# A change to a kernel

A Trainium2 kernel in raw Bass. Each change is traced through the code before it is run; then its result is given, and at the end why.

## The inputs

From the reference program:

~~~python
kernel_name = 'mk_lm_tower_d4_tok_ids256_r4_7a4506'
~~~

The reference program's inputs, by name, type and shape:

~~~text
x: int32 [64, 256]
itok_BS_0_255: int32 [64, 256]
itok_BS_0_511: int32 [64, 256]
itok_BS_0_127: int32 [64, 256]
itok_BS_0_63: int32 [64, 256]
itok_BS_0_3: int32 [64, 256]
L0_tok_E_et: float32 [64, 16]
L0_tok_E_fc: float32 [64, 16]
L0_tok_E_sc: float32 [128, 16]
L0_tok_E_of: float32 [128, 16]
L0_tok_E_tt: float32 [64, 16]
L0_tok_E_rc: float32 [4, 16]
L0_tok_W: float32 [64, 96]
L0_tok_b: float32 [64]
L0_tok_gamma: float32 [64]
L0_tok_beta: float32 [64]
L0_attn_Wq: float32 [64, 64]
L0_attn_Wk: float32 [64, 64]
L0_ffn_gamma: float32 [64]
L0_ffn_beta: float32 [64]
L0_ffn_Wr: float32 [64, 8]
L0_ffn_br: float32 [8]
L0_ffn_W1: float32 [8, 64, 128]
L0_ffn_b1: float32 [8, 128]
L0_ffn_W2: float32 [8, 128, 64]
L0_ffn_b2: float32 [8, 64]
L1_attn_w_qkv: float32 [64, 192]
L1_attn_b_qkv: float32 [192]
L1_attn_w_proj: float32 [64, 64]
L1_attn_b_proj: float32 [64]
L1_ffn_Wr: float32 [64, 8]
L1_ffn_br: float32 [8]
L1_ffn_W1: float32 [8, 64, 128]
L1_ffn_b1: float32 [8, 128]
L1_ffn_W2: float32 [8, 128, 64]
L1_ffn_b2: float32 [8, 64]
L1_ffn_gamma: float32 [64]
L1_ffn_beta: float32 [64]
L2_attn_WQ: float32 [64, 512]
L2_attn_WK: float32 [64, 512]
L2_attn_WV: float32 [64, 512]
L2_attn_Wout: float32 [512, 64]
L2_attn_bout: float32 [64]
L2_ffn_W_gat: float32 [64, 16]
L2_ffn_att_src: float32 [4, 4]
L2_ffn_att_dst: float32 [4, 4]
L2_ffn_b_gat: float32 [16]
L2_ffn_ln_gamma: float32 [16]
L2_ffn_ln_beta: float32 [16]
L2_ffn_W1: float32 [4, 64, 128]
L2_ffn_b1: float32 [4, 128]
L2_ffn_W2: float32 [4, 128, 64]
L2_ffn_b2: float32 [4, 64]
L2_ffn_edge_index: int32 [2, 262144]
L3_attn_w_qkv: float32 [64, 192]
L3_attn_w_proj: float32 [64, 64]
L3_attn_b_proj: float32 [64]
L3_attn_slopes: float32 [8]
L3_ffn_gate_w: float32 [64, 16]
L3_ffn_gate_b: float32 [16]
L3_ffn_w1: float32 [16, 64, 128]
L3_ffn_w2: float32 [16, 64, 128]
L3_ffn_w3: float32 [16, 128, 64]
~~~

## The kernel

This version passes the check below. Parts that the changes do not touch are left out, as marked.

~~~python
from contextlib import ExitStack
import concourse.bass as bass
from concourse import mybir
F32 = mybir.dt.float32
BF16 = mybir.dt.bfloat16
I32 = mybir.dt.int32
ACT = mybir.ActivationFunctionType
ALU = mybir.AluOpType
AX = mybir.AxisListType
ds = bass.ds
P = 128
D = 64
B, S = 64, 256
TOKENS = B * S
TILES = TOKENS // P
TPB = S // P
BIG = 1e30
def bc(ap, axis, n):
    shape = list(ap.shape)
    shape.insert(axis, n)
    return ap.unsqueeze(axis).broadcast_to(shape)
# ... lines 22 to 24 left out
def chain(eng, sem, i=0, per=0, base=0):
    n = [0]
    def link(ins):
        n[0] += 1
        ins.then_inc(sem, 1)
        eng.wait_ge(sem, base + i * per + n[0])
    link.count = n
    return link
# ... lines 33 to 39 left out
    def sb(self, name, shape, dt=F32):
        return self.ctx.enter_context(self.nc.sbuf_tensor(f"{self.name}_{name}", shape, dt))
    def ps(self, name, shape, dt=F32):
        return self.ctx.enter_context(self.nc.psum_tensor(f"{self.name}_{name}", shape, dt))
    def sem(self, name):
        s = self.nc.alloc_semaphore(f"{self.name}_{name}")
        self.sems.append(s)
        return s
# ... lines 48 to 55 left out
        made = st.sem("made")
        with nc.Block() as block:
            @block.vector
            def _(v):
                nc.vector.memset(g.XT[D:P, :], 0.0)
# ... lines 61 to 73 left out
def embed(nc, g, ids, tables, W, b):
# ... lines 75 to 85 left out
    with Stage(nc, "embed") as st:
# ... lines 87 to 91 left out
        scale = st.sb("scale", [D, 1])
# ... lines 93 to 102 left out
        bias = st.sb("bias", [P, D])
# ... lines 104 to 106 left out
        cleared, loaded, own = st.sem("cleared"), st.sem("loaded"), st.sem("vec_own")
# ... lines 108 to 115 left out
        with nc.Block() as block:
            @block.sync
            def _(sp):
                sp.dma_start(w[:], W).then_inc(loaded, 16)
                sp.dma_start(bias[:], b.partition_broadcast(P)).then_inc(loaded, 16)
                sp.wait_ge(cleared, 1)
                for n, grp in enumerate(groups):
                    for m, k in enumerate(grp):
                        sp.dma_start(eg[64 * m:64 * m + V[k], n, EMB * k:EMB * (k + 1)], tables[k]).then_inc(loaded, 16)
            @block.gpsimd
            def _(pool):
# ... lines 127 to 130 left out
                def then(ins):
                    nonlocal done
                    ins.then_inc(sel_ready, 1)
                    done += 1
                    pool.wait_ge(sel_ready, done)
                for n, grp in enumerate(groups):
                    for m in range(2):
                        half = sel[:, n, 64 * m:64 * m + 64]
                        k = grp[m] if len(grp) == 2 else grp[0]
                        then(nc.gpsimd.affine_select(out=half, in_=half, compare_op=ALU.is_equal, fill=0.0, base=-k,
                                                     pattern=[[0, 64]], channel_multiplier=1))
# ... lines 142 to 156 left out
            def _(v):
# ... lines 158 to 190 left out
                def collect(i):
                    v.wait_ge(z_full, i + 1)
                    to = g.H[:, 4 * i:4 * i + 4, :].rearrange("p (b t) d -> p b t d", b=2)
# ... lines 194 to 208 left out
            def _(pe):
# ... lines 210 to 212 left out
                nc.tensor.transpose(prep[0:KD, 0:D], wq[:], g.ident[0:D, 0:D]).then_inc(pe_prep, 1)
                pe.wait_ge(loaded, 16 * SMALL)
                pe.wait_ge(prep_read, 1)
                for n in range(NG):
                    t = nc.tensor.transpose(prep[0:KD, n * P:(n + 1) * P], eg[:, n, :], g.ident[:])
# ... lines 218 to 234 left out
                for i in range(NI):
                    if i + 1 < NI:
                        spread_ids(i + 1)
                    pe.wait_ge(hot_full, 2 * (i + 1))
                    if i >= 2:
                        pe.wait_ge(z_read, i - 1)
                    for j in range(4):
                        to = z[i % 2][:, j // 2, (j % 2) * 3 * D:(j % 2 + 1) * 3 * D]
                        for n in range(NG):
# ... lines 244 to 250 stand in the diff
    with Stage(nc, name) as st:
        xn = st.sb("xn", [P, 2, HT, D])
        stats = st.sb("stats", [P, TILES, 6])
        mean, var, std, rstd, gap = (st.sb(n, [P, TILES]) for n in ("mean", "var", "std", "rstd", "gap"))
        if gamma is not None:
            gam, bet = st.sb("gamma", [P, D]), st.sb("beta", [P, D])
        if transposed:
            pt = [st.ps(f"pt{k}", [P, HT // 2 * P]) for k in range(2)]
        params, own = st.sem("params"), st.sem("vec_own")
        var_ready, std_ready = st.sem("var_ready"), st.sem("std_ready")
        normed, turned, evacuated, kept = (st.sem(n) for n in ("normed", "turned", "evacuated", "kept"))
        copies = keep is not None and transposed
        doubled_in = st.sem("doubled_in")
        with nc.Block() as block:
            if doubled:
                @block.sync
                def _(sp):
                    for c in range(2 * NI):
                        sp.wait_ge(evacuated, 4 + 2 * (c + 1))
                        s = slice(c * HT * P, (c + 1) * HT * P)
                        sp.dma_start(g.XT[D:P, s], g.XT[0:D, s]).then_inc(doubled_in, 16)
                    sp.wait_ge(doubled_in, 16 * 2 * NI)
            if gamma is not None:
                @block.sync
                def _(sp):
                    sp.dma_start(gam[:], gamma.partition_broadcast(P)).then_inc(params, 16)
                    sp.dma_start(bet[:], beta.partition_broadcast(P)).then_inc(params, 16)
            @block.vector
            def _(v):
                vec = nc.vector
                link = chain(v, own)
                for t in range(TILES):
                    m = vec.bn_stats(stats[:, t, :], src[:, t, :])
# ... lines 284 to 287 left out
                link(vec.tensor_tensor(gap[:], even, odd, ALU.subtract))
                vec.tensor_scalar(mean[:], mean[:], 0.5, None, ALU.mult)
                link(vec.tensor_tensor(gap[:], gap[:], gap[:], ALU.mult))
                vec.scalar_tensor_tensor(var[:], gap[:], N2 / 2, var[:], ALU.mult, ALU.add).then_inc(var_ready, 1)
                v.wait_ge(std_ready, 1)
                link(vec.reciprocal(rstd[:], std[:]))
                if gamma is not None:
                    v.wait_ge(params, 32)
                base = link.count[0]
                steps = [lambda to, x, s: vec.tensor_tensor(to, x, bc(mean[:, s], 2, D), ALU.subtract),
                         lambda to, x, s: vec.tensor_tensor(to, x, bc(rstd[:, s], 2, D), ALU.mult)]
# ... lines 299 to 305 stand in the diff
                to_keep = None if transposed else g.H if add is not None else keep
                with v.Fori(0, NI) as i:
                    for n, step in enumerate(steps):
                        last = n == len(steps) - 1
                        for k in range(2):
                            s = ds((i * 2 + k) * HT, HT)
                            if n == 0:
                                if transposed:
                                    v.wait_ge(turned, 2 * i + k + 1)
                                if copies:
                                    v.wait_ge(kept, 2 * i + k + 1)
                            else:
                                v.wait_ge(own, base + i * 2 * (len(steps) - 1) + 2 * (n - 1) + k + 1)
                            to = to_keep[:, s, :] if last and to_keep is not None else xn[:, k]
                            m = step(to, src[:, s, :] if n == 0 else xn[:, k], s)
                            m.then_inc(normed if last else own, 1)
                    if not transposed:
                        v.wait_ge(normed, 2 * i + 2)
            @block.scalar
            def _(act):
                act.wait_ge(var_ready, 1)
                nc.scalar.activation(std[:], var[:], ACT.Sqrt, bias=g.eps[:], scale=1.0 / D).then_inc(std_ready, 1)
                if transposed:
# ... lines 329 to 331 left out
                    with act.Fori(0, NI) as i:
                        for k in range(2):
                            if copies:
                                act.wait_ge(normed, 2 * i + k + 1)
                                nc.scalar.copy(keep[:, ds((i * 2 + k) * HT, HT), :], xn[:, k]).then_inc(kept, 1)
                            act.wait_ge(turned, 2 * i + k + 3)
                            if packed:
                                nc.scalar.copy(g.XT[:, ds((i * 2 + k) * (HT // 2) * P, HT // 2 * P)], pt[k][:]).then_inc(evacuated, 2)
                                continue
                            xt = g.XT[0:D, ds((i * 2 + k) * HT * P, HT * P)].rearrange("d (m two q) -> d m two q", two=2, q=P)
                            for odd in range(2):
                                nc.scalar.copy(xt[:, :, odd, :], pt[k][D * odd:D * odd + D, :].rearrange("d (m q) -> d m q", q=P)).then_inc(evacuated, 1)
            if transposed:
                @block.tensor
                def _(pe):
                    pe.sem_inc(turned, 2)
                    with pe.Fori(0, NI) as i:
                        for k in range(2):
                            pe.wait_ge(normed, 2 * i + k + 1)
# ... lines 351 to 355 left out
def top2_steps(nc, v, link, st, L, G, E, hot, tmp):
# ... lines 357 to 359 left out
    made = st.sem("rev_made")
# ... lines 361 to 388 left out
def route(nc, g, name, Wr, br, E, probs=False):
    with Stage(nc, name) as st:
# ... lines 391 to 393 left out
        bias = st.sb("bias", [P, E])
# ... lines 395 to 398 left out
        loaded, own, part_full = st.sem("loaded"), st.sem("vec_own"), st.sem("part_full")
        if probs:
            rsum, mx = st.sb("rsum", [P, TILES]), st.sb("mx", [P, TILES])
# ... lines 402 to 407 left out
            def _(sp):
                sp.dma_start(w[0:D, :], Wr).then_inc(loaded, 16)
                sp.dma_start(w[D:P, :], Wr).then_inc(loaded, 16)
                sp.dma_start(bias[:], br.partition_broadcast(P)).then_inc(loaded, 16)
# ... lines 412 to 444 left out
            def _(pool):
                parts["pool"](pool)
                gates.gpsimd()
            @block.scalar
            def _(act):
                if probs:
                    act.wait_ge(shifted, 1)
                    nc.scalar.activation(L, L, ACT.Exp).then_inc(exped, 1)
                else:
                    parts["act"](act)
                gates.scalar(act)
class GateSplit:
# ... lines 457 to 465 left out
    def vector(self, eng, link, G):
        v, E = self.nc.vector, self.E
        hi, mid, lo = (self.g3[:, :, n * E:(n + 1) * E] for n in range(3))
# ... lines 469 to 491 left out
    made = st.sem("rev_made")
# ... lines 493 to 513 left out
def experts(nc, g, name, W1, W2, b1=None, b2=None, Wg=None, target=None):
    E, _, F = W1.shape
    U = 512
    NB = TOKENS // (2 * U)
# ... lines 518 to 520 left out
    halves = [slice(0, D), slice(D, P)]
# ... lines 522 to 532 left out
        hp = [st.ps(f"hp{s}", [F, 2, U]) for s in range(SLOTS)]
# ... lines 534 to 537 left out
        loaded, cleared, picked, own = st.sem("loaded"), st.sem("cleared"), st.sem("picked"), st.sem("vec_own")
# ... lines 539 to 667 left out
                def add(i):
                    v.wait_ge(y_turned, i + 1)
                    h = target[:, 8 * i:8 * i + 8, :].rearrange("p t d -> p (t d)")
                    nc.vector.tensor_tensor(h, h, yt[:], ALU.add).then_inc(y_added, 1)
# ... lines 672 to 687 left out
    def sb(name, shape, dt=F32):
        return ctx.enter_context(nc.sbuf_tensor(name, shape, dt))
    g.H = sb("H", [P, TILES, D])
    g.X = sb("X", [P, TILES, D])
    g.XT = sb("XT", [P, TOKENS])
    g.GT = sb("GT", [P, TOKENS], BF16)
    g.ident, g.ones = sb("ident", [P, P]), sb("ones", [P, P])
    g.identb = sb("identb", [P, P], BF16)
    g.eps, g.lane = sb("eps", [P, 1]), sb("lane", [P, 1])
# ... lines 697 to 703 left out
            def _(sp):
                for q in range(4):
                    t = slice(q * TILES // 4, (q + 1) * TILES // 4)
                    sp.dma_start(o[:, t, :], g.H[:, t, :]).then_inc(stored, 16)
                sp.wait_ge(stored, 64)
def attn0(nc, g, I):
    layernorm(nc, g, "ln_a0", g.H, keep=g.X, transposed=True)
    scale = D ** -0.5
# ... lines 712 to 715 left out
        prob = st.sb("prob", [P, 2, TPB, S])
        probT = st.sb("probT", [P, 2, TPB, S])
        mx, nm, rs, rr = (st.sb(n, [P, 2, TPB]) for n in ("mx", "nm", "rs", "rr"))
# ... lines 719 to 728 left out
            def _(sp):
                sp.dma_start(wq[:], I["L0_attn_Wq"]).then_inc(loaded, 16)
                sp.dma_start(wk[:], I["L0_attn_Wk"]).then_inc(loaded, 16)
# ... lines 732 to 805 left out
def attn2(nc, g, I):
    layernorm(nc, g, "ln_ac", g.H, transposed=True, doubled=True)
    HEADS = 8
    HP = HEADS // 2
    NB = 4
    scale = float((D / HEADS) ** -0.5)
    halves = [slice(0, D), slice(D, P)]
    with Stage(nc, "attc") as st:
# ... lines 814 to 826 left out
        mx, nm, rs, lnv, r = (st.sb(n, [P, 2, 2, HP, TPB]) for n in ("mx", "nm", "rs", "lnv", "r"))
        rT = st.sb("rT", [2 * HEADS, 2, P])
        prob = spare[:, 4096:4096 + 2 * 2 * TPB * S].rearrange("p (k n a s) -> p k n a s", k=2, n=2, a=TPB)
# ... lines 830 to 843 left out
        rows_in = [st.sem(f"rows_in{k}") for k in range(2)]
        def x(b, half):
            return g.XT[half, b * S:(b + 1) * S]
        with nc.Block() as block:
# ... lines 848 to 860 left out
            def _(pool):
                nc.gpsimd.memset(bout[:], 0.0).then_inc(pool_made, 1)
                pool.wait_ge(pool_made, 1)
                nc.gpsimd.tensor_copy(pair_sum[0:D, :], g.ident[0:D, 0:D]).then_inc(pool_made, 1)
                pool.wait_ge(pool_made, 2)
                nc.gpsimd.tensor_copy(pair_sum[D:P, :], g.ident[D:P, D:P]).then_inc(pool_made, 1)
            @block.tensor
            def _(pe):
# ... lines 869 to 897 left out
                def values(b):
                    if b:
                        pe.wait_ge(summed, 4 * (b - 1) + 3)
                    for j, half in enumerate(halves):
                        m = nc.tensor.matmul(sc[1][:, j, :], x(b, half)[:, j * P:(j + 1) * P], Bm[half, :], start=True, stop=True)
                    m.then_inc(x_full, 1)
                def scores(b, hp):
# ... lines 905 to 921 left out
                def turned_scores(b, hp):
# ... lines 923 to 931 left out
                def weigh(b, hp):
# ... lines 933 to 940 left out
                def turn_back(b):
# ... lines 942 to 957 left out
                for i in range(-2, B + 1):
                    for hp in range(HP):
# ... lines 960 to 967 left out
                        if hp == 1:
                            if i + 3 < B:
                                queries(i + 3)
                            if 0 <= i - 1 < B:
                                turn_back(i - 1)
                        if hp == 2 and 0 <= i + 1 < B:
                            turn_rows(i + 1)
                        if hp == 3 and i + 3 < B:
                            values(i + 3)
            @block.scalar
            def _(act):
                nc.scalar.preload_act_table_set("natural_log_exp_and_others")
                for n, w in enumerate(("WQ", "WK", "WV")):
                    act.wait_ge(w_turned, n + 1)
                    nc.scalar.copy(wT[w].rearrange("d h c -> d (h c)"), tx[0:D, 0:HEADS * D]).then_inc(w_moved, 1)
                def exps(b, hp):
                    act.wait_ge(max_ready, 4 * b + hp + 1)
                    if 4 * b + hp >= 2:
                        act.wait_ge(totaled, 4 * b + hp - 1)
                    for n in range(2):
                        for a in range(TPB):
                            m = nc.scalar.activation(prob[:, hp % 2, n, a, :], sc[(0, 1, 1, 0)[hp]][:, n, a * S:(a + 1) * S], ACT.Exp,
                                                     bias=nm[:, b % 2, n, hp, a:a + 1], scale=scale)
# ... lines 991 to 996 left out
                def turned_exps(b, hp):
                    act.wait_ge(st_full, 4 * b + hp + 1)
                    if 4 * b + hp >= 2:
                        act.wait_ge(pv_done, 4 * b + hp - 1)
                    nc.scalar.activation(probT[:, hp % 2].rearrange("p n j s -> p n (j s)"), sct[:], ACT.Exp,
                                         scale=scale).then_inc(probT_ready, 1)
                def move_o(b):
                    act.wait_ge(pv_done, 4 * b + 4)
                    if b >= 2:
                        act.wait_ge(o_turned, b - 1)
                    nc.scalar.activation(o[:, b % 2, :], op[:, 0:S], ACT.Identity, bias=bout[:]).then_inc(o_moved, 1)
                act.wait_ge(loaded, 80)
                for i in range(-2, B + 1):
# ... lines 1010 to 1019 stand in the diff
            def _(v):
                vec = nc.vector
                link = chain(v, own)
                vec.tensor_copy(less[:, 0:D], g.ident[0:D, 0:D])
                link(vec.tensor_copy(less[:, D:P], g.ident[0:D, 0:D]))
                link(vec.tensor_scalar(less[0:1, :], less[0:1, :], -1.0, None, ALU.add))
                v.wait_ge(ab_made, 1)
                link(vec.tensor_copy(raw[:, 0, :], sc[0][0:D, 0, :]))
                heads = raw[:, 0, :].rearrange("p (h d) -> p h d", d=D)
                link(vec.tensor_copy(lnv[0:D, 0].rearrange("p n h a -> p (n h a)")[:, 0:HEADS], heads[:, :, 0]))
                vec.tensor_tensor(heads, heads, bc(lnv[0:D, 0].rearrange("p n h a -> p (n h a)")[:, 0:HEADS], 2, D),
                                  ALU.subtract).then_inc(ab_moved, 1)
                v.wait_ge(ab_made, 2)
                vec.tensor_copy(raw[:, 1, :], sc[1][0:D, 0, :]).then_inc(ab_moved, 1)
                for n, t in enumerate((A, Bm)):
                    v.wait_ge(ab_spread, n + 1)
                    vec.tensor_copy(t[:], sc[n][:, 1, :]).then_inc(ab_ready, 1)
                def move_queries(b):
                    v.wait_ge(t_full, b + 1)
                    vec.tensor_copy(tT[:, b % NB].rearrange("p h s -> p (h s)"), sc[0][:].rearrange("p b c -> p (b c)")).then_inc(t_moved, 1)
                def move_values(b):
                    v.wait_ge(x_full, b + 1)
                    vec.tensor_copy(xB[:, b % NB], sc[1][:]).then_inc(x_moved, 1)
                def maxima(b, hp):
                    v.wait_ge(s_full, 4 * b + hp + 1)
                    best = mx[:, b % 2, :, hp, :]
                    link(vec.tensor_reduce(best, sc[(0, 1, 1, 0)[hp]][:].rearrange("p n (a s) -> p n a s", s=S), AX.X, ALU.max))
                    vec.tensor_scalar(nm[:, b % 2, :, hp, :], best, -scale, None, ALU.mult).then_inc(max_ready, 1)
                def totals(b, hp):
                    v.wait_ge(summed, 4 * b + hp + 1)
                    vec.reduce_sum(rs[:, b % 2, :, hp, :], prob[:, hp % 2], AX.X).then_inc(totaled, 1)
                def shift(b):
                    v.wait_ge(ln_ready, b + 1)
                    vec.scalar_tensor_tensor(r[:, b % 2], lnv[:, b % 2], -1.0 / scale, mx[:, b % 2], ALU.mult,
                                             ALU.subtract).then_inc(r_ready, 1)
                def move_rows(b):
                    v.wait_ge(r_turned, b + 1)
                    if b >= 2:
                        v.wait_ge(rows_in[b % 2], 32 * (b // 2))
                    vec.tensor_copy(rT[:, b % 2, :], rp).then_inc(r_moved, 1)
                def add(b):
                    v.wait_ge(o_turned, b + 1)
                    h = g.H[:, b * TPB:(b + 1) * TPB, :].rearrange("p a d -> p (a d)")
                    vec.tensor_tensor(h, h, ott, ALU.add).then_inc(h_added, 1)
# ... lines 1064 to 1083 left out
def narrow_attention(nc, g, name, w_qkv, w_proj, b_proj, b_qkv=None, slopes=None, neighbours=31):
    layernorm(nc, g, "ln_" + name, g.H, transposed=True)
    HEADS, DH = 8, D // 8
    linear = slopes is not None
    scale = DH ** -0.5
    def cols(u):
        return slice(u * P, (u + 1) * P) if linear else slice(u, S, 2)
    with Stage(nc, name) as st:
        wqk, wkv, wp = st.sb("wqk", [P, P]), st.sb("wkv", [P, P]), st.sb("wp", [P, D])
        bp = st.sb("bp", [P, D])
# ... lines 1094 to 1118 left out
        else:
            mask = st.sb("mask", [P, 4, P], BF16)
            maskf = st.sb("maskf", [P, P])
            prob = st.sb("prob", [P, 2, HEADS, P])
            bq, bk, bv = st.sb("bq", [D, 1]), st.sb("bk", [D, 1]), st.sb("bv", [P, D])
            mx, nm, rs, rr = (st.sb(n, [P, 2, HEADS]) for n in ("mx", "nm", "rs", "rr"))
# ... lines 1125 to 1133 left out
        else:
            max_ready, normed, turned, maxed, inverted = (
                st.sem(n) for n in ("max_ready", "normed", "turned", "maxed", "inverted"))
# ... lines 1137 to 1150 left out
        with nc.Block() as block:
# ... lines 1152 to 1169 left out
            def _(pool):
                n = [0]
                def then(ins):
                    n[0] += 1
                    ins.then_inc(built, 1)
                    pool.wait_ge(built, n[0])
                pool.wait_ge(cleared, NCLEAR)
                for t, pat, mul in ((headsf[:], [[-DH, HEADS], [1, D]], 0), (headsp[:], [[-DH, HEADS]], 1)):
                    then(nc.gpsimd.affine_select(out=t, in_=t, compare_op=ALU.is_ge, fill=0.0, base=0, pattern=pat,
                                                 channel_multiplier=mul))
                    then(nc.gpsimd.affine_select(out=t, in_=t, compare_op=ALU.is_ge, fill=0.0, base=DH - 1,
                                                 pattern=[[-a, c] for a, c in pat], channel_multiplier=-mul))
# ... lines 1182 to 1266 left out
                def project(b, k):
                    pe.wait_ge(o_moved, 2 * b + 2 + 2)
                    for a in range(TPB):
                        m = nc.tensor.matmul(pp[:, a, :], oT[:, k, a * P:(a + 1) * P], wp[:], start=True, stop=True)
                    m.then_inc(proj_done, 1)
# ... lines 1272 to 1302 left out
            def _(act):
# ... lines 1304 to 1325 left out
                def exps(b, u):
                    act.wait_ge(max_ready, 2 * b + u + 1)
                    act.wait_ge(turned, 2 * b + u + 1)
                    for h in range(HEADS):
                        m = nc.scalar.activation(prob[:, u, h, :], sp_[u][:, h, :], ACT.Exp, bias=nm[:, u, h:h + 1],
                                                 scale=scale, accum_out=rs[:, u, h:h + 1])
# ... lines 1332 to 1362 left out
            def _(v):
# ... lines 1364 to 1389 left out
                def maxima(b, u):
                    v.wait_ge(s_full, 2 * b + u + 1 + 4)
                    nc.vector.tensor_reduce(mx[:, u], sp_[u][:], AX.X, ALU.max).then_inc(maxed, 1)
                    v.wait_ge(maxed, 2 * b + u + 1)
                    nc.vector.tensor_scalar(nm[:, u], mx[:, u], -scale, None, ALU.mult).then_inc(max_ready, 1)
                def normalize(b, u):
                    v.wait_ge(s_read, 2 * b + u + 1 + 2)
                    nc.vector.reciprocal(rr[:, u], rs[:, u]).then_inc(inverted, 1)
                    v.wait_ge(inverted, 2 * b + u + 1)
                    nc.vector.tensor_tensor(prob[:, u], prob[:, u], bc(rr[:, u], 2, P), ALU.mult).then_inc(normed, 1)
# ... lines 1400 to 1415 left out
                def mask_queries(b, k):
# ... lines 1417 to 1420 left out
                    if linear:
                        v.wait_ge(pv_done, 2 * b + 2)
                        nc.vector.tensor_tensor(qd[0:D, k, :], q_s[0:D, k, P:S], qdec_t[0:D], ALU.mult).then_inc(qd_ready, 1)
                def decayed(b, u):
                    v.wait_ge(s_full, 2 * b + u + 1 + 4)
                    v.wait_ge(pv_done, 2 * b + u + 3)
                    nc.vector.tensor_tensor(weights[:, u], sp_[u][:], decay[:], ALU.mult).then_inc(w_ready, 1)
                def take_state(b):
                    v.wait_ge(state_full, b + 1)
                    v.wait_ge(pv_done, 2 * b + 4)
                    nc.vector.tensor_tensor(state[0:D].rearrange("p (h d) -> p h d", h=HEADS),
                                            stp.rearrange("p (h d) -> p h d", h=HEADS), bc(headsp[0:D], 2, DH),
                                            ALU.mult).then_inc(state_ready, 1)
                def add(b):
                    v.wait_ge(proj_done, b + 1 + 2)
                    nc.vector.tensor_tensor(out[:], pp, bc(bp[:], 1, TPB), ALU.add).then_inc(added, 1)
                    v.wait_ge(added, b + 2)
                    h = g.H[:, ds(b * TPB, TPB), :]
                    nc.vector.tensor_tensor(h, h, out[:], ALU.add).then_inc(own, 1)
                def sequence(b, k, first=False, last=False):
# ... lines 1441 to 1444 left out
                    else:
                        normalize(b, 0)
                        maxima(b, 1)
# ... lines 1448 to 1452 left out
                    else:
                        normalize(b, 1)
                        if not last:
                            maxima(b + 1, 0)
                        if not first:
                            add(b - 1)
                        if last:
                            v.wait_ge(own, B - 1)
                            add(b)
                take_v(0, 0)
                mask_queries(0, 0)
                if not linear:
# ... lines 1465 to 1472 stand in the diff
def route_sequences(nc, g, name, Wr, br, E):
    capacity = float(-(-TOKENS * 5 // (4 * E)))
    with Stage(nc, name) as st:
        w, bias = st.sb("w", [P, E]), st.sb("bias", [B, E])
        mean = st.sb("mean", [P, B])
        rw, load, hot, tmp, gt = (st.sb(n, [B, 1, E]) for n in ("rw", "load", "hot", "tmp", "gt"))
        mx, rs = st.sb("mx", [B, 1]), st.sb("rs", [B, 1])
        diag = st.sb("diag", [B, B, E])
        G = st.sb("G", [P, TILES, E])
        rest = st.sb("rest", [P, TILES, E])
        small = st.ps("small", [P, 2, E])
        spread = st.ps("spread", [P, B, E])
        loaded, own = st.sem("loaded"), st.sem("vec_own")
# ... lines 1486 to 1488 left out
        with nc.Block() as block:
            parts = {}
            @block.sync
            def _(sp):
                sp.dma_start(w[0:D, :], Wr).then_inc(loaded, 16)
                sp.dma_start(w[D:P, :], Wr).then_inc(loaded, 16)
                sp.dma_start(bias[:], br.partition_broadcast(B)).then_inc(loaded, 16)
# ... lines 1496 to 1506 left out
            def _(v):
                link = chain(v, own)
                def softmax(turn):
                    link(nc.vector.tensor_reduce(mx[:], rw[:], AX.XY, ALU.max))
                    nc.vector.tensor_scalar(rw[:], rw[:], mx[:], None, ALU.subtract).then_inc(shifted, 1)
# ... lines 1512 to 1515 left out
                nc.vector.tensor_scalar(mean[:], mean[:], 1.0 / S, None, ALU.mult).then_inc(mean_ready, 1)
# ... lines 1517 to 1535 left out
            def _(pool):
                parts["pool"](pool)
                gates.gpsimd()
            @block.scalar
            def _(act):
                for turn in range(2):
                    act.wait_ge(shifted, turn + 1)
                    nc.scalar.activation(rw[:], rw[:], ACT.Exp).then_inc(exped, 1)
                parts["act"](act)
                gates.scalar(act)
# ... lines 1546 to 1550 left out
EDGES = 262144
ROW = EDGES // P
# ... lines 1553 to 1555 left out
def sort_edges(nc, g, keys, edges):
    NB = ROW // P
# ... lines 1558 to 1560 left out
    with Stage(nc, "sort") as st:
# ... lines 1562 to 1577 left out
        loaded, own, ready, turned, flipped, copied = (
            st.sem(n) for n in ("loaded", "vec_own", "ready", "turned", "flipped", "copied"))
        def halves(buf, half):
            s = buf.rearrange("p (n two h) -> p n two h", two=2, h=half)
            return s[:, :, 0, :], s[:, :, 1, :]
        with nc.Block() as block:
            @block.sync
            def _(sp):
                rows = edges.rearrange("two (p f) -> two p f", p=P)
                sp.dma_start(bufs[0].bitcast(I32), rows[0]).then_inc(loaded, 16)
                sp.dma_start(dst[:], rows[1]).then_inc(loaded, 16)
# ... lines 1589 to 1611 left out
            def _(v):
# ... lines 1613 to 1617 left out
                def step(src, half, mirrored=False, done=None, second=None):
# ... lines 1619 to 1625 left out
                    last = nc.vector.tensor_tensor(high, a, b, ALU.max)
# ... lines 1627 to 1664 left out
TAB = CH + HEADS2
ST = 2 * HEADS2 + CH
class Gat:
    def __init__(self, nc, g, ctx):
        def sb(name, shape, dt=F32):
            return ctx.enter_context(nc.sbuf_tensor("gat_" + name, shape, dt))
        flat = g.X[:].rearrange("p t d -> p (t d)")
        self.keys, self.dst, self.src_row, self.keep = (flat[:, n * ROW:(n + 1) * ROW] for n in range(4))
        self.start_row, self.end_row = (sb(n, [P, TILES], I32) for n in ("start_row", "end_row"))
        self.first_row = sb("first_row", [P, 1], I32)
# ... lines 1675 to 1679 left out
        self.t_starts = nc.dram_tensor("gat_starts", [EDGES + TOKENS, HEADS2], F32).ap()
# ... lines 1681 to 1688 left out
def locate_runs(nc, g, q):
    COLS = 16
# ... lines 1691 to 1693 left out
        lane = st.sb("iota", [P, COLS, P], BF16)
# ... lines 1695 to 1702 left out
        own, made, values_ready, spread_ready, hot_ready, counted, passed, copied, summed, ends_ready, ends_out = (
            st.sem(n) for n in ("vec_own", "made", "values_ready", "spread_ready", "hot_ready", "counted", "pe_passed",
                                "copied", "summed", "ends_ready", "ends_out"))
# ... lines 1706 to 1744 left out
            def _(sp):
                sp.wait_ge(ends_ready, 1)
                with nc.allow_non_contiguous_dma(reason="two columns, turned"):
                    sp.dma_start(q.t_edge_dst.rearrange("two p -> p two"), ends[:]).then_inc(ends_out, 16)
                sp.wait_ge(ends_out, 16)
# ... lines 1750 to 1810 left out
        hp = st.ps("h", [P, 2, TILES // 2, CH])
        own, loaded, cleared, full, tabled, out, zeroed, scattered, gathered, firsts_out = (
            st.sem(n) for n in ("vec_own", "loaded", "cleared", "full", "tabled", "out", "zeroed", "scattered",
                                "gathered", "firsts_out"))
# ... lines 1815 to 1838 left out
            def _(pe):
                pe.wait_ge(loaded, 64)
                for t in range(TILES):
                    half, c = slice(D * (t % 2), D * (t % 2) + D), t // 2
                    m = nc.tensor.matmul(hp[:, t % 2, c, :], g.XT[half, c * P:(c + 1) * P], w[half, :], start=True, stop=True)
                m.then_inc(full, 1)
# ... lines 1845 to 1881 left out
class RunningSoftmax:
# ... lines 1883 to 1888 left out
    def maxima(self, v, link, out, before, e, keep):
        C = self.C
# ... lines 1891 to 1898 left out
    def sums(self, v, link, out, before, keep, values, weights=None):
        C = self.C
# ... lines 1901 to 1917 left out
def edge_softmax(nc, g, q):
    C = 64
# ... lines 1920 to 1922 left out
        rows = flat[:, 0:2 * C * TAB].rearrange("p (k c r) -> p k c r", k=2, r=TAB)
        starts = st.sb("starts", [P, 2, C, HEADS2])
        idx, keep = st.sb("idx", [P, 2, C], I32), st.sb("keep", [P, 2, C])
# ... lines 1926 to 1929 left out
        own, idx_ready, rows_used, passed, diff_ready, exped, state_ready, starts_used = (
            st.sem(n) for n in ("vec_own", "idx_ready", "rows_used", "pool_passed", "diff_ready", "exped",
                                "state_ready", "starts_used"))
# ... lines 1933 to 1960 left out
            def _(act):
                with act.Fori(0, NI) as i:
                    for k in range(2):
                        act.wait_ge(diff_ready, 2 * i + k + 1)
                        nc.scalar.activation(soft.diff[:], soft.diff[:], ACT.Exp).then_inc(exped, 1)
# ... lines 1966 to 2024 left out
        loaded, moved, own, diff_ready, exped, done, first_in, weighed, merged_ready, stored = (
            st.sem(n) for n in ("loaded", "moved", "vec_own", "diff_ready", "exped", "done", "first_in",
                                "weighed", "merged_ready", "stored"))
# ... lines 2028 to 2042 left out
            def _(pool):
                at = bass.IndirectOffsetOnAxis(ap=q.first_end[:], axis=0)
                nc.gpsimd.indirect_dma_start(out=first[:], out_offset=None, in_=q.t_state, in_offset=at).then_inc(first_in, 16)
                pool.wait_ge(merged_ready, 1)
                pool.wait_ge(first_in, 16)
                nc.gpsimd.indirect_dma_start(out=q.t_state, out_offset=at, in_=merged[:], in_offset=None).then_inc(stored, 16)
                pool.wait_ge(stored, 16)
            @block.scalar
            def _(act):
                act.wait_ge(diff_ready, 1)
                nc.scalar.activation(soft.diff[:], soft.diff[:], ACT.Exp).then_inc(exped, 1)
                act.wait_ge(diff_ready, 2)
                nc.scalar.activation(weight[:], weight[:], ACT.Exp).then_inc(weighed, 1)
# ... lines 2056 to 2093 left out
    GROUPS = 4
# ... lines 2095 to 2105 left out
        own, loaded, diff_ready, exped, var_ready, std_ready = (
            st.sem(n) for n in ("vec_own", "loaded", "diff_ready", "exped", "var_ready", "std_ready"))
# ... lines 2108 to 2112 left out
            def _(sp):
                for n, t in enumerate((b_gat, gamma, beta)):
                    sp.dma_start(params[:, n, :], t.partition_broadcast(P)).then_inc(loaded, 16)
# ... lines 2116 to 2167 left out
            def _(pool):
                for t in range(TILES):
                    nc.gpsimd.indirect_dma_start(
                        out=run[:, t, :], out_offset=None, in_=q.t_state,
                        in_offset=bass.IndirectOffsetOnAxis(ap=q.end_row[:, t:t + 1], axis=0)).then_inc(gathered[t // GT], 16)
                parts["pool"](pool)
                gates.gpsimd()
            @block.tensor
            def _(pe):
                gates.tensor(pe)
# ... lines 2178 to 2236 left out
~~~

## The check

Each version is built for the chip and then run in the instruction-level simulator with its race detector on. The run must end, and the outputs must be finite and agree with the reference within bounds. A version can fail by a data race, a semaphore race, a deadlock, NaN or inf, wrong values, a read of memory that it has not written, or a refusal by the build. The simulator fills memory that was never written with NaN and refuses most reads of bytes that still belong to an earlier tile.

## Change 1, to the kernel above

~~~diff
--- before.py
+++ after.py
@@ -244,7 +244,7 @@
                             t = nc.tensor.matmul(to, hot[:, i % 2, n, j * P:(j + 1) * P],
                                                  parts[:, n].rearrange("p s d -> p (s d)"), start=n == 0, stop=n == NG - 1)
                     t.then_inc(z_full, 1)
-def layernorm(nc, g, name, src, gamma=None, beta=None, keep=None, transposed=False, add=None, packed=False, doubled=False):
+def layernorm(nc, g, name, src, gamma=None, beta=None, keep=None, transposed=False, add=None, packed=False, doubled=False, constant=False):
     HT = 16
     NI = TILES // (2 * HT)
     N2 = D // 2
@@ -299,7 +299,7 @@
                 if gamma is not None:
                     steps += [lambda to, x, s: vec.tensor_tensor(to, x, bc(gam[:], 1, HT), ALU.mult),
                               lambda to, x, s: vec.tensor_tensor(to, x, bc(bet[:], 1, HT), ALU.add)]
-                if doubled:
+                if doubled or constant:
                     steps += [lambda to, x, s: vec.memset(to[:, :, 0], 1.0)]
                 if add is not None:
                     steps += [lambda to, x, s: vec.tensor_tensor(to, x, add[:, s, :], ALU.add)]
@@ -1010,10 +1010,10 @@
                     for hp in range(HP):
                         if hp == 1 and 0 <= i + 1 < B:
                             logs(i + 1)
+                        if 0 <= i < B:
+                            turned_exps(i, hp)
                         if i + 2 < B:
                             exps(i + 2, hp)
-                        if 0 <= i < B:
-                            turned_exps(i, hp)
                         if hp == 0 and 0 <= i - 1 < B:
                             move_o(i - 1)
             @block.vector
@@ -1465,8 +1465,245 @@
                     maxima(0, 0)
                 pipeline(v, sequence)
 def attn1(nc, g, I):
-    narrow_attention(nc, g, "attb", I["L1_attn_w_qkv"], I["L1_attn_w_proj"], I["L1_attn_b_proj"],
-                     b_qkv=I["L1_attn_b_qkv"])
+    layernorm(nc, g, "ln_attb", g.H, transposed=True, packed=True, constant=True)
+    HEADS, DH, NEIGHBOURS = 8, 8, 31
+    SETS, GROUPS, ROWS = 2, 4, 32
+    NB = 4
+    scale = float(DH ** -0.5)
+    halves = [slice(0, D), slice(D, P)]
+    lanes = [slice(ROWS * c, ROWS * c + ROWS) for c in range(GROUPS)]
+    with Stage(nc, "attb") as st:
+        w, first_row, bias = st.sb("w", [P, 3 * D]), st.sb("first_row", [P, 3 * D]), st.sb("bias", [P, 3 * D])
+        is_first = st.sb("is_first", [P, 1])
+        wide = st.sb("wide", [P, 2, SETS, P])
+        wp, bp = st.sb("wp", [P, D]), st.sb("bp", [P, D])
+        minus = st.sb("minus", [P, P])
+        maskf, mask = st.sb("maskf", [P, P]), st.sb("mask", [P, 4, P], BF16)
+        ident4 = st.sb("ident4", [P, 4, P], BF16)
+        q, k = st.sb("q", [P, NB, SETS, S]), st.sb("k", [P, NB, SETS, S])
+        vx = st.sb("vx", [P, NB, 2, HEADS, DH + 1])
+        prob = st.sb("prob", [P, GROUPS, 2, SETS, P])
+        mx = st.sb("mx", [P, 2, 2, SETS, GROUPS])
+        rows = st.sb("rows", [HEADS, 2, S])
+        inv = st.sb("inv", [P, 2, HEADS])
+        o = st.sb("o", [P, 2, HEADS, DH])
+        oz = st.sb("oz", [P, 2, S])
+        r1, r2 = st.ps("r1", [P, GROUPS, 512]), st.ps("r2", [P, GROUPS, 512])
+        scores_p = r1[:].rearrange("p c (u s k) -> p c u s k", u=2, s=SETS)
+        turned_p = r2[:].rearrange("p c (u s k) -> p c u s k", u=2, s=SETS)
+        qk_p = r1[:, 0:2, :].rearrange("p a (w s j) -> p a w s j", w=2, s=SETS)
+        v_p = r1[:, 2, 0:2 * D].rearrange("p (u d) -> p u d", u=2)
+        rows_p = r1[0:HEADS, 2, S:2 * S].rearrange("h (u j) -> h u j", u=2)
+        add_p = r1[:, 2, 2 * D:2 * D + TPB * D]
+        ot_p = r1[:, 3, 0:P]
+        o_p = r2[:, 0, 0:2 * HEADS * (DH + 1)].rearrange("p (u h c) -> p u h c", u=2, h=HEADS)
+        names = ("loaded", "made", "own", "ready", "biased", "qk_full", "qk_moved", "misc_full", "misc_read", "rows_ready",
+                 "s_full", "max_ready", "st_full", "prob_ready", "o_full", "normed", "inverted", "ot_full", "ot_moved")
+        (loaded, made, own, ready, biased, qk_full, qk_moved, misc_full, misc_read, rows_ready,
+         s_full, max_ready, st_full, prob_ready, o_full, normed, inverted, ot_full, ot_moved) = (st.sem(n) for n in names)
+        rows_in = [st.sem(f"rows_in{n}") for n in range(2)]
+        with nc.Block() as block:
+            @block.sync
+            def _(sp):
+                w_qkv = I["L1_attn_w_qkv"]
+                for half in halves:
+                    sp.dma_start(w[half, :], w_qkv).then_inc(loaded, 16)
+                    sp.dma_start(wp[half, :], I["L1_attn_w_proj"]).then_inc(loaded, 16)
+                sp.dma_start(first_row[:], w_qkv[0].partition_broadcast(P)).then_inc(loaded, 16)
+                sp.dma_start(bias[:], I["L1_attn_b_qkv"].partition_broadcast(P)).then_inc(loaded, 16)
+                sp.dma_start(bp[:], I["L1_attn_b_proj"].partition_broadcast(P)).then_inc(loaded, 16)
+                for b in range(B):
+                    sp.wait_ge(rows_ready, b + 1)
+                    for s in range(SETS):
+                        sp.dma_start(q[DH:P:ROWS, b % NB, s, :], rows[GROUPS * s:GROUPS * s + GROUPS, b % 2, :]).then_inc(rows_in[b % 2], 16)
+            @block.gpsimd
+            def _(pool):
+                n = [0]
+                def then(ins):
+                    n[0] += 1
+                    ins.then_inc(made, 1)
+                    pool.wait_ge(made, n[0])
+                then(nc.gpsimd.memset(maskf[:], 0.0))
+                r, short = NEIGHBOURS // 2, P - NEIGHBOURS
+                lo, hi = maskf[:, 0:short], maskf[:, NEIGHBOURS:P]
+                then(nc.gpsimd.affine_select(out=lo, in_=lo, compare_op=ALU.is_ge, fill=-BIG, base=r,
+                                             pattern=[[1, short]], channel_multiplier=-1))
+                then(nc.gpsimd.affine_select(out=hi, in_=hi, compare_op=ALU.is_ge, fill=-BIG, base=r - NEIGHBOURS,
+                                             pattern=[[-1, short]], channel_multiplier=1))
+                then(nc.gpsimd.tensor_copy(mask[:], bc(maskf[:], 1, 4)))
+                then(nc.gpsimd.tensor_copy(ident4[:], bc(g.identb[:], 1, 4)))
+                then(nc.gpsimd.tensor_scalar(minus[:], g.ident[:], -1.0, None, ALU.mult))
+                then(nc.gpsimd.memset(vx[:], 1.0))
+                then(nc.gpsimd.memset(oz[:], 0.0))
+                pool.wait_ge(loaded, 112)
+                for c in range(8):
+                    h = g.H[:, 16 * c:16 * c + 16, :]
+                    nc.gpsimd.tensor_tensor(h, h, bc(bp[:], 1, 16), ALU.add).then_inc(biased, 1)
+            @block.tensor
+            def _(pe):
+                pe.wait_ge(loaded, 112)
+                pe.wait_ge(made, 8)
+                pe.wait_ge(ready, 2)
+                def half_x(b, a):
+                    return g.XT[halves[a], b * P:(b + 1) * P]
+                def project(b):
+                    for which in range(2):
+                        for s in range(SETS):
+                            for a in range(TPB):
+                                m = nc.tensor.matmul(qk_p[:, a, which, s, :], wide[halves[a], which, s, :], half_x(b, a),
+                                                     start=True, stop=True)
+                    m.then_inc(qk_full, 1)
+                def values(b):
+                    for u in range(2):
+                        for a in range(TPB):
+                            m = nc.tensor.matmul(v_p[halves[a], u, :], half_x(b, a)[:, u:P:2], w[halves[a], 2 * D:3 * D],
+                                                 start=True, stop=True)
+                    return m
+                def turn_maxima(b):
+                    for u in range(2):
+                        m = nc.tensor.matmul(rows_p[:, u, :], mx[:, b % 2, u].rearrange("p s c -> p (s c)"), minus[:],
+                                             start=True, stop=True)
+                    return m
+                def project_out(b):
+                    pe.wait_ge(ot_moved, 2 * b + 2)
+                    for a in range(TPB):
+                        m = nc.tensor.matmul(add_p[:, a * D:(a + 1) * D], oz[:, b % 2, a * P:(a + 1) * P], wp[:], start=True, stop=True)
+                    return m
+                def scores(b):
+                    pe.wait_ge(qk_moved, b + 1)
+                    pe.wait_ge(misc_read, b + 1)
+                    if b >= 3:
+                        pe.wait_ge(ot_moved, 2 * (b - 2))
+                    for c in range(GROUPS):
+                        nc.tensor.matmul(r1[:, c, :], g.identb[:], mask[:], start=True, stop=False)
+                    for u in range(2):
+                        for s in range(SETS):
+                            for c, lane in enumerate(lanes):
+                                m = nc.tensor.matmul(scores_p[:, c, u, s, :], q[lane, b % NB, s, u:S:2], k[lane, b % NB, s, u:S:2],
+                                                     start=False, stop=u + s == 2)
+                    m.then_inc(s_full, 1)
+                def turned_scores(b):
+                    pe.wait_ge(rows_in[b % 2], 32 * (b // 2 + 1))
+                    if b:
+                        pe.wait_ge(normed, b)
+                    for c in range(GROUPS):
+                        nc.tensor.matmul(r2[:, c, :], mask[:, 0, :], ident4[:], start=True, stop=False)
+                    for u in range(2):
+                        for s in range(SETS):
+                            for c, lane in enumerate(lanes):
+                                m = nc.tensor.matmul(turned_p[:, c, u, s, :], k[lane, b % NB, s, u:S:2], q[lane, b % NB, s, u:S:2],
+                                                     start=False, stop=u + s == 2)
+                    m.then_inc(st_full, 1)
+                def weigh(b):
+                    pe.wait_ge(prob_ready, b + 1)
+                    for u in range(2):
+                        for h in range(HEADS):
+                            m = nc.tensor.matmul(o_p[:, u, h, :], prob[:, h % GROUPS, u, h // GROUPS, :], vx[:, b % NB, u, h, :],
+                                                 start=True, stop=True)
+                    m.then_inc(o_full, 1)
+                def turn_back(b):
+                    pe.wait_ge(normed, b + 1)
+                    nc.tensor.transpose(ot_p, o[:].rearrange("p u h c -> p (u h c)"), g.ident[:]).then_inc(ot_full, 1)
+                for i in range(-2, B + 2):
+                    if 0 <= i + 1 < B:
+                        scores(i + 1)
+                    if 0 <= i < B:
+                        turned_scores(i)
+                    if 0 <= i + 1 < B:
+                        pe.wait_ge(max_ready, i + 2)
+                    if i + 1 >= B:
+                        pe.wait_ge(misc_read, i + 2)
+                    if i + 2 < B:
+                        project(i + 2)
+                        m = values(i + 2)
+                    if 0 <= i + 1 < B:
+                        m = turn_maxima(i + 1)
+                    if 0 <= i - 2:
+                        m = project_out(i - 2)
+                    m.then_inc(misc_full, 1)
+                    if 0 <= i - 1 < B:
+                        turn_back(i - 1)
+                    if 0 <= i < B:
+                        weigh(i)
+            @block.scalar
+            def _(act):
+                def exps(b):
+                    act.wait_ge(st_full, b + 1)
+                    if b:
+                        act.wait_ge(o_full, b)
+                    nc.scalar.activation(prob[:].rearrange("p c u s k -> p (c u s k)"), r2[:].rearrange("p c n -> p (c n)"), ACT.Exp,
+                                         scale=scale).then_inc(prob_ready, 1)
+                def move_queries_keys(b):
+                    act.wait_ge(qk_full, b + 1)
+                    for which, to in enumerate((q, k)):
+                        m = nc.scalar.copy(to[:, b % NB].rearrange("p s (a j) -> p a s j", a=TPB), qk_p[:, :, which])
+                    m.then_inc(qk_moved, 1)
+                def move_turned(b):
+                    act.wait_ge(ot_full, b + 1)
+                    if b >= 2:
+                        act.wait_ge(misc_full, b + 3)
+                    for u, half in enumerate(halves):
+                        nc.scalar.copy(oz[half, b % 2, u:S:2], ot_p[half, :]).then_inc(ot_moved, 1)
+                act.wait_ge(made, 8)
+                for i in range(-2, B + 1):
+                    if 0 <= i < B:
+                        exps(i)
+                    if i + 2 < B:
+                        move_queries_keys(i + 2)
+                    if 0 <= i - 1:
+                        move_turned(i - 1)
+            @block.vector
+            def _(v):
+                vec = nc.vector
+                link = chain(v, own)
+                v.wait_ge(loaded, 112)
+                link(vec.memset(wide[:], 0.0))
+                link(vec.tensor_tensor(is_first[:], g.ident[:, 0:1], g.ident[:, D:D + 1], ALU.add))
+                link(vec.tensor_tensor(w[:], w[:], first_row[:], ALU.subtract))
+                link(vec.scalar_tensor_tensor(w[:], bias[:], is_first[:], w[:], ALU.mult, ALU.add))
+                for which in range(2):
+                    to = wide[:, which].rearrange("p s (c r) -> p (s c) r", r=ROWS)[:, :, 0:DH]
+                    m = vec.tensor_copy(to, w[:, which * D:(which + 1) * D].rearrange("p (h r) -> p h r", r=DH))
+                m.then_inc(ready, 1)
+                to = wide[:, 1].rearrange("p s (c r) -> p (s c) r", r=ROWS)[:, :, DH:DH + 1]
+                vec.tensor_copy(to, bc(is_first[:], 1, HEADS)).then_inc(ready, 1)
+                v.wait_ge(made, 8)
+                def maxima(b):
+                    v.wait_ge(s_full, b + 1)
+                    vec.tensor_reduce(mx[:, b % 2].rearrange("p u s c -> p c u s"), scores_p, AX.X, ALU.max).then_inc(max_ready, 1)
+                def move_values(b):
+                    return vec.tensor_copy(vx[:, b % NB, :, :, 0:DH], v_p.rearrange("p u (h c) -> p u h c", h=HEADS))
+                def move_rows(b):
+                    if b >= 2:
+                        v.wait_ge(rows_in[b % 2], 32 * (b // 2))
+                    m = vec.tensor_copy(rows[:, b % 2, :].rearrange("h (j u) -> h u j", u=2), rows_p)
+                    m.then_inc(rows_ready, 1)
+                def add(b):
+                    if b % 8 == 0:
+                        v.wait_ge(biased, b // 8 + 1)
+                    h = g.H[:, b * TPB:(b + 1) * TPB, :].rearrange("p a d -> p (a d)")
+                    return vec.tensor_tensor(h, h, add_p, ALU.add)
+                def normalize(b):
+                    v.wait_ge(o_full, b + 1)
+                    vec.reciprocal(inv[:], o_p[:, :, :, DH]).then_inc(inverted, 1)
+                    v.wait_ge(inverted, b + 1)
+                    if b:
+                        v.wait_ge(ot_full, b)
+                    vec.tensor_tensor(o[:], o_p[:, :, :, 0:DH], bc(inv[:], 3, DH), ALU.mult).then_inc(normed, 1)
+                for i in range(-2, B + 2):
+                    if 0 <= i + 1 < B:
+                        maxima(i + 1)
+                    v.wait_ge(misc_full, i + 3)
+                    if 0 <= i + 1 < B:
+                        move_rows(i + 1)
+                    if i + 2 < B:
+                        m = move_values(i + 2)
+                    if 0 <= i - 2:
+                        m = add(i - 2)
+                    m.then_inc(misc_read, 1)
+                    if 0 <= i < B:
+                        normalize(i)
+                v.wait_ge(misc_read, B + 4)
 def attn3(nc, g, I):
     narrow_attention(nc, g, "attd", I["L3_attn_w_qkv"], I["L3_attn_w_proj"], I["L3_attn_b_proj"],
                      slopes=I["L3_attn_slopes"])
~~~

### Trace

1. The diff in order.
 - `layernorm` gains `constant`. The memset of feature 0 now runs for `doubled or constant`, touching `xn` and the `own`/`normed` counts.
 - attn2, scalar queue: `turned_exps(i, hp)` moves ahead of `exps(i + 2, hp)`.
 - `attn1` is rewritten. It uses `r1` and `r2` (four PSUM banks each), `q`/`k`/`vx` with 4 slots, `rows`/`mx`/`oz` with 2, 19 semaphores plus `rows_in[0..1]`, and updates of `g.H`.

2. Layernorm. With `gamma` None there are 3 steps, and waits of `base + i*4 + 2*(n-1) + k + 1` match four `own` increments per trip. `packed` writes tile 2c to XT partitions 0-63 and tile 2c+1 to 64-127, at columns 128c. `half_x(b, a)` reads exactly tile 2b+a.

3. Is replacing feature 0 by 1 sound? Normalized features sum to zero, so x0·w0 is minus the other features' sum times w0. `w - first_row` does that and leaves row 0 (and row 64) zero. `is_first` is 1 on partitions 0 and 64, so `bias` lands there. Each link waits for the previous. The values hold.

4. attn2 swap: can ACT now block on PE? At (i,2) ACT wants `st_full`. PE `scores(i+2,2)` reuses `sc[1]` after exps(i+2,1), which ACT issued one slot earlier. `values(i+3)` at hp 3 wants `summed` 4(i+2)+3, that is exps(i+2,2), also an earlier slot. PE lines 960-967 are left out, so their order inside a slot is not seen. No printed wait makes `turned_scores(i,hp)` need exps(i+2,hp). Both functions keep their own waits, so buffer reuse stays guarded.

5. Space. Globals: H 32768, X 32768, XT 65536, GT 32768, ident and ones 1024, identb 256: about 165128 bytes. The stage: q and k 16384, prob 8192, vx 2304, wide 2048, rows 2048, oz 2048, masks and minus 3072, w, first_row and bias 2304, wp and bp 512, the rest about 708: 39620. The total is about 204750 against about 208 KiB, so more than 5 KiB remains beside the small unseen globals. PSUM is 4+4 banks, exactly 8.

6. Setup counts. `loaded`: 2×2×16 + 3×16 = 112. `made`: memset, two selects, two copies, minus, vx, oz = 8. `ready`: 2. All match the waits. `biased` reaches 8; `add(b)` at b=0, 8, ..., 56 waits for 1..8, and 16 tiles are 8 sequences. H is therefore ordered between Pool and DVE.

7. Layout. Head h=4s+c sits at rows 32c..32c+7 of set s. `wide` is zeroed, so the remaining lane rows give 0. k row 8 gets `is_first`·x = 1; q row 8 is 0 until the DMA. `rows_p[h, u, j]` = -mx, `rows` stores it at 2j+u, and the DMA puts heads 4s..4s+3 on partitions 8, 40, 72, 104. Transposed scores then hold k·q - max, with `mask[:,0,:].T @ ident4` giving the mask transposed. The `vx` partition 64a+m is token 128a+2m+u, parity index 64a+m, which agrees with `q[..., u:S:2]`. Weigh uses prob c=h%4, s=h//4. Column 8 of vx is 1, so it sums the probabilities.

8. PE trips.
 - i=-2: project(0), values(0), misc_full 1.
 - i=-1: scores(0) needs qk_moved 1, misc_read 1; then max_ready 1, project(1), turn_maxima(0), misc_full 2.
 - i=0: scores(1), turned_scores(0) needs rows_in[0] 32; misc_full 3; weigh(0).
 - i=2: scores(3) needs qk_moved 4, misc_read 4, ot_moved 2; turned_scores(2) needs rows_in[0] 64, normed 2.
 - i=65: misc_read 67, project_out(63) needs ot_moved 128.
 ACT reaches move_turned(63) at i=64. DVE has 68 trips, final wait B+4 = 68.

9. Is there a cycle? Besides max_ready i+2 and prob_ready i+1, which trip i of DVE and ACT gives after scores(i+1) and turned_scores(i), issued before those waits, PE trip i needs misc_read i+2, qk_moved i+2, normed i, rows i and ot_moved 2(i-1), all produced by trip i-1 of DVE, SP or ACT. Those need PE trip i-1: DVE normalize(i-1) wants weigh(i-1) and turn_back(i-2), both there. move_turned(b) wants misc_full b+3, PE trip b. No cycle.

10. Reuse. Does project overwrite unread scores? It follows max_ready i+2. Is bank 2 still being read by DVE? The next write there waits for misc_read i+2. Bank 3 `ot_p`: scores waits for ot_moved 2(b-2); at i=63, with no scores left, project_out(61) waits for 124 before turn_back(62). `r2`: weigh follows prob_ready, and the next turned_scores follows normed. q slot 0 for b=4: ACT waits for qk_full 5, after turned_scores(0). `oz` is guarded by misc_full b+3. `rows[b%2]` waits for 32*(b//2), 32 per sequence, so parity semaphores do not mix. Columns of bank 2 are 0-127, 128-255, 256-511: disjoint.

11. Can row tiles collide? scores and turned_scores send lane c to bank c, and project sends half a to bank a. `values` sends row tiles 0 and 64 into one bank, at partitions 0-63 and 64-127. AWS's wording in the Trainium skill's PSUM page forbids different row tiles in one bank at the same time, yet its measured collision is per bank × quadrant, and these quadrants differ. That stays a small risk.

12. Accumulation. One full-bank `start=True` mask matmul per bank sets the bits, then `start=False` matmuls add; that is the rule of the same page. Only the last sub-block has `stop=True`, and stop has no effect on hardware by that page.

13. Legality. DVE ops have at most one PSUM input, Pool touches only SBUF, PSUM writes are PE's fp32. The maxima operand has four free dimensions, within the 4-D pattern. Masked scores near -1e30 give exp 0 and each window keeps 31 keys, so the sum is positive.

14. Weighing: no fault found. The riskiest new access is the DMA into row 8 of `q`, closed by `pe.wait_ge(rows_in[b % 2], 32 * (b // 2 + 1))` and the chain through `misc_full`. The remaining doubts are the shared bank in `values` and the unseen PE order in attn2. The forecast is a pass.

Verdict before the run: it passes the check (chance of passing: 77 in 100).

### Result

The version passed the check. It also gave the right result on a Trainium2 chip.

## Why change 1 passed

A near version failed with a data race:

~~~text
PsumBankConflict: PSUM bank conflict (core 0): Activation READ(attb_r1) and the earlier DVE READ(attb_r1) both use PSUM bank 0, partitions 0-31, and nothing orders them: the earlier instruction is DVE instruction #1424 and engine Activation is only synchronized with DVE instructions through #1422.
Prior Instruction I-12083 : DVE TensorCopy out=[dt.float32@attb_k_set+256:[[2048, 128], [1, 256]]] in=[dt.float32@attb_r1_set+384:[[2048, 128], [512, 2], [1, 128]]]  update:S[attb_k_moved]++1
Current Instruction I-11430 : ACT TensorCopy wait:S[attb_qk_full]>=1 out=[dt.float32@attb_q_set:[[2048, 128], [1, 256]]] in=[dt.float32@attb_r1_set:[[2048, 128], [512, 2], [1, 128]]] 
~~~

From that version to this one (the hunks that bear on the fault; 2 others are left out):

~~~diff
--- before.py
+++ after.py
@@ -1571,6 +1571,5 @@
                     return m
                 def scores(b):
-                    pe.wait_ge(q_moved, b + 1)
-                    pe.wait_ge(k_moved, b + 1)
+                    pe.wait_ge(qk_moved, b + 1)
                     pe.wait_ge(misc_read, b + 1)
                     if b >= 3:
@@ -1635,9 +1634,9 @@
                     nc.scalar.activation(prob[:].rearrange("p c u s k -> p (c u s k)"), r2[:].rearrange("p c n -> p (c n)"), ACT.Exp,
                                          scale=scale).then_inc(prob_ready, 1)
-                def move_queries(b):
+                def move_queries_keys(b):
                     act.wait_ge(qk_full, b + 1)
-                    for s in range(SETS):
-                        m = nc.scalar.copy(q[:, b % NB, s, :].rearrange("p (a j) -> p a j", a=TPB), qk_p[:, :, 0, s, :])
-                    m.then_inc(q_moved, 1)
+                    for which, to in enumerate((q, k)):
+                        m = nc.scalar.copy(to[:, b % NB].rearrange("p s (a j) -> p a s j", a=TPB), qk_p[:, :, which])
+                    m.then_inc(qk_moved, 1)
                 def move_turned(b):
                     act.wait_ge(ot_full, b + 1)
@@ -1673,9 +1672,4 @@
                     v.wait_ge(s_full, b + 1)
                     vec.tensor_reduce(mx[:, b % 2].rearrange("p u s c -> p c u s"), scores_p, AX.X, ALU.max).then_inc(max_ready, 1)
-                def move_keys(b):
-                    v.wait_ge(qk_full, b + 1)
-                    for s in range(SETS):
-                        m = vec.tensor_copy(k[:, b % NB, s, :].rearrange("p (a j) -> p a j", a=TPB), qk_p[:, :, 1, s, :])
-                    m.then_inc(k_moved, 1)
                 def move_values(b):
                     return vec.tensor_copy(vx[:, b % NB, :, :, 0:DH], v_p.rearrange("p u (h c) -> p u h c", h=HEADS))
@@ -1700,6 +1694,4 @@
                     if 0 <= i + 1 < B:
                         maxima(i + 1)
-                    if i + 2 < B:
-                        move_keys(i + 2)
                     v.wait_ge(misc_full, i + 3)
                     if 0 <= i + 1 < B:
~~~

After `project`, banks 0 and 1 of `r1` hold the queries and keys, and each bank holds both, because `qk_p` takes `[:, a, which, s, :]`. Two engines draining them would meet in one bank. In this version the Activation queue alone does it: `for which, to in enumerate((q, k))`, then `m.then_inc(qk_moved, 1)`. Vector's reads of banks 0 and 1 are `maxima`. PE issues `project` only after `pe.wait_ge(max_ready, i + 2)`, so `qk_full` reaches Activation after that read. The next `scores` waits for `qk_moved`, so the next `maxima` follows the copies. In the same phase Vector reads only bank 2 of `r1` (`v_p`, `rows_p`, `add_p`); `normalize` reads `o_p`, which lies in `r2`.

The near version had Vector's `move_keys` and Activation's `move_queries` both released by `qk_full`, with no wait between them. The message names that pair: DVE instruction #1424 reads `r1+384` (keys, set 1) into `k`, Activation reads `r1` (queries) into `q`, both in bank 0, and Activation is synchronized with DVE only through #1422. PE waited for both `q_moved` and `k_moved`, which protected its next write but did not order the two readers.

The rule comes from the message. The Trainium skill's PSUM page agrees: reads against reads on one bank and quadrant collide, even at disjoint columns. The near version on a chip: not run.

The trace in hindsight. The forecast was right. Step 10 carried most of it: `project` after `max_ready`, bank 2 behind `misc_read`, bank 3 behind `ot_moved`, `r2` behind `prob_ready` and `normed`. It looked at overwrites, though, and never asked whether Activation and Vector read one `r1` bank at the same time, which is how the near version fails. The `max_ready` line it quoted does order `maxima` before the copies, so the closure is partial.

Step 4 rested on the left-out PE lines of attn2; the pass settles that the swap does not deadlock in the simulator. Step 11's doubt about two row tiles writing different quadrants of bank 2 caused no wrong result in the chip run.

To carry over. When the evacuation of a PSUM tile is divided between Activation and Vector, list the banks each engine reads after the shared semaphore: two reads of one bank and quadrant need an order between them even at disjoint columns, and a later PE wait on both does not give it.
